# A change to a kernel

A Trainium2 kernel in raw Bass. Each change is traced through the code before it is run; then its result is given, and at the end why.

## The inputs

From the reference program:

~~~python
kernel_name = 'mk_xattn_ffn_d2_seqx_r8_df4a0a'
~~~

The reference program's inputs, by name, type and shape:

~~~text
x: float32 [64, 64, 128]
ctx_768: float32 [64, 64, 96]
mask_BxS_bf1: bool [64, 64]
mask_BxS2_bf1: bool [64, 64]
L0_xattn_Wq: float32 [128, 128]
L0_xattn_Wk: float32 [96, 128]
L0_xattn_Wv: float32 [96, 128]
L0_xattn_W_film_in: float32 [128, 256]
L0_xattn_b_film_in: float32 [256]
L0_xattn_W_film_out: float32 [128, 256]
L0_xattn_b_film_out: float32 [256]
L0_xattn_g_norm_in: float32 [128]
L0_xattn_b_norm_in: float32 [128]
L0_xattn_g_norm_out: float32 [128]
L0_xattn_b_norm_out: float32 [128]
L0_xattn_g_ffn: float32 [128]
L0_xattn_b_ffn: float32 [128]
L0_xattn_W1: float32 [128, 512]
L0_xattn_b1: float32 [512]
L0_xattn_W2: float32 [512, 128]
L0_xattn_b2: float32 [128]
L0_xattn_log_dt: float32 [128]
L0_xattn_A_re: float32 [128, 64]
L0_xattn_A_im: float32 [128, 64]
L0_xattn_C_re: float32 [128, 64]
L0_xattn_C_im: float32 [128, 64]
L0_xattn_D_skip: float32 [128]
L0_xattn_mod_gate: float32 []
L0_ffn_rw1: float32 [128, 512]
L0_ffn_rb1: float32 [512]
L0_ffn_rw2: float32 [512, 8]
L0_ffn_rb2: float32 [8]
L0_ffn_ew1: float32 [8, 128, 512]
L0_ffn_eb1: float32 [8, 512]
L0_ffn_ew2: float32 [8, 512, 128]
L0_ffn_eb2: float32 [8, 128]
L1_xattn_Wq: float32 [128, 128]
L1_xattn_bq: float32 [128]
L1_xattn_Wk: float32 [96, 128]
L1_xattn_bk: float32 [128]
L1_xattn_Wv: float32 [96, 128]
L1_xattn_bv: float32 [128]
L1_xattn_Wo: float32 [128, 128]
L1_xattn_bo: float32 [128]
L1_xattn_scale: float32 [1]
L1_ffn_Wg: float32 [8, 128]
L1_ffn_W1: float32 [8, 256, 128]
L1_ffn_b1: float32 [8, 256]
L1_ffn_A1: float32 [8, 16, 128]
L1_ffn_B1: float32 [8, 256, 16]
L1_ffn_W2: float32 [8, 128, 256]
L1_ffn_b2: float32 [8, 128]
L1_ffn_A2: float32 [8, 16, 256]
L1_ffn_B2: float32 [8, 128, 16]
L1_ffn_W3: float32 [8, 256, 128]
L1_ffn_b3: float32 [8, 256]
L1_ffn_A3: float32 [8, 16, 128]
L1_ffn_B3: float32 [8, 256, 16]
~~~

## The kernel

This version passes the check below. Parts that the changes do not touch are left out, as marked.

~~~python
from contextlib import ExitStack
import numpy as np
import concourse.bass as bass
# ... lines 4 to 9 stand in the diff
P = 128
B, T, D = 64, 64, 128
DC = 96
NT = B * T // P
TB = 4
NBLK = NT // TB
H0, DH0 = 4, 32
H1, DH1 = 16, 8
KTOP = 32
NS = 64
HID = 512
NE = 8
CAP = 512
HE = 256
R = 16
# ... lines 25 to 28 left out
ROUND = float(1.5 * 2 ** 23)
# ... lines 30 to 36 left out
class Steps:
    def __init__(self, eng, sem):
        self.eng, self.sem, self.n = eng, sem, 0
    def did(self, ins):
        ins.then_inc(self.sem, 1)
        self.n += 1
    def wait(self):
        self.eng.wait_ge(self.sem, self.n)
    def then(self, ins):
        self.did(ins)
        self.wait()
    def passed(self):
        self.eng.sem_inc(self.sem, 1)
        self.n += 1
        self.wait()
    def clear(self):
        self.wait()
        self.eng.sem_clear(self.sem)
        self.n = 0
class Chip:
    def __init__(self, nc, ctx):
        self.nc, self.ctx = nc, ctx
        self.own, self.before = [], []
    def sb(self, name, shape, dt=F32, ctx=None):
        return (ctx or self.ctx).enter_context(self.nc.sbuf_tensor(name, shape, dt))
    def ps(self, name, shape, ctx, dt=F32):
        return ctx.enter_context(self.nc.psum_tensor(name, shape, dt))
    def sem(self, name):
        self.own.append(self.nc.alloc_semaphore(name=name))
        return self.own[-1]
# ... lines 67 to 71 left out
        self.own, self.before = [], self.own
# ... lines 73 to 88 left out
def after(eng, sem, n):
    if not isinstance(n, int) or n > 0:
        eng.wait_ge(sem, n)
def wide(ap, shape):
    return ap.to_broadcast(shape)
# ... lines 94 to 123 left out
        st = C.sb("st", [P, NT, 6], ctx=ctx)
# ... lines 125 to 128 left out
        pst = C.ps("pst", [P, 512], ctx)
# ... lines 130 to 195 left out
            def _(pe):
                pe.wait_ge(s["ident"], 1)
                pe.wait_ge(s["vec"], 16 * len(VEC))
                pe.transpose(psv[:, 0:NVEC], vrow[:], G.ident[0:NVEC, 0:NVEC]).then_inc(s["vec_ps"], 1)
                pe.wait_ge(s["tmf"], 1)
                pe.transpose(pst[:, 0:NT], tmf[:], G.ident[0:NT, 0:NT]).then_inc(s["tm_ps"], 1)
# ... lines 202 to 313 left out
        xs, cs, cb = two("xs", [P, D]), two("cs", [P, DC]), two("cb", [P, DC])
# ... lines 315 to 329 left out
        loaded = [C.sem(f"att0_ctx_loaded{j}") for j in range(2)]
# ... lines 331 to 335 left out
            def _(sp):
                def rows(t):
                    return ctx_v[bass.ds(t * P, P), :]
                def slot(x):
                    a, c = x.by(2), x.by(-1)
                    if a.real():
                        after(sp, s["turned"], a.t - 1)
                        sp.dma_start(cs[a.j][:], rows(a.t)).then_inc(loaded[a.j], 16)
                    if c.real():
                        after(sp, s["u"], c.t - 1)
                        sp.dma_start(cb[c.j][:], rows(c.t)).then_inc(again[c.j], 16)
                sweep(sp, slot, *SWEEP)
# ... lines 348 to 361 left out
                        pool.tensor_copy(xs[g.j][:], G.XT[:, g.t, :]).then_inc(s["xs"], 1)
# ... lines 363 to 375 left out
                    pool.tensor_copy(xs[j][:], G.XT[:, j, :]).then_inc(s["xs"], 1)
# ... lines 377 to 492 left out
def convolution(nc, C, A, G):
    CH = 16
# ... lines 495 to 497 left out
        psy = [C.ps(f"psy{j}", [P, CH, NT], ctx) for j in range(2)]
# ... lines 499 to 503 left out
        loaded = [C.sem(f"conv_toeplitz_loaded{j}") for j in range(2)]
        with nc.Block() as block:
            @block.sync
            def _(sp):
                sp.wait_ge(s["zero"], 2)
                for g in range(NG):
                    j = g % 2
                    if g >= 2:
                        sp.wait_ge(s["y"], g - 1)
                    for b2 in range(2):
                        src = bass.AP(G.kd.tensor, g * (CH * P) + 1, [[1, T], [P, CH], [1, T]])
                        sp.dma_start(toe[j][T * b2:T * b2 + T, :, T * b2:T * b2 + T], src).then_inc(loaded[j], 16)
            @block.gpsimd
            def _(pool):
                pool.sem_inc(s["y_sum"], 2)
# ... lines 519 to 532 left out
                        pool.tensor_tensor(yn[j][:], ym[j][:], G.FO[:, :, bass.ds(g * CH + D, CH)], ALU.add).then_inc(s["step"], 1)
                        pool.wait_ge(s["step"], g + 1)
                        pool.tensor_tensor(G.XT[:, :, ch], G.XT[:, :, ch], yn[j][:], ALU.add).then_inc(s["y_sum"], 1)
# ... lines 536 to 555 left out
            def _(act):
                act.sem_inc(s["rev_sb"], 2)
                act.preload_act_table(ACT.Copy)
                with act.Fori(0, NBLK // 2) as i:
                    for j in range(2):
                        b = i * 2 + j
                        act.wait_ge(s["rev"], b + 1)
                        act.activation(G.XM[:, bass.ds(b * TB, TB), :], psr[j][:], ACT.Copy).then_inc(s["rev_sb"], 1)
            @block.vector
            def _(dve):
                dve.sem_inc(s["y_film"], 2)
                with dve.Fori(0, NG // 2) as i:
                    for j in range(2):
                        g = i * 2 + j
                        dve.wait_ge(s["y"], g + 1)
                        dve.wait_ge(s["y_sum"], g + 1)
                        dve.tensor_tensor(ym[j][:], psy[j][:].rearrange("p c b -> p b c"),
                                          G.FO[:, :, bass.ds(g * CH, CH)], ALU.mult).then_inc(s["y_film"], 1)
def normalise_rows(nc, C, G, tag, src, then=None):
    with ExitStack() as ctx:
        st = C.sb(tag + "st", [P, NT, 6], ctx=ctx)
# ... lines 577 to 582 left out
            def _(act):
                act.wait_ge(s["var"], 1)
                act.activation(root[:], var[:], ACT.Sqrt).then_inc(s["root"], 1)
            @block.vector
            def _(dve):
                step = Steps(dve, s["dve"])
                step.scratch = G.scratch[:]
                row_statistics(dve, step, src, st)
                mean_and_variance(dve, step, st, G.mean[:], var[:], tmp[:])
                dve.tensor_scalar(var[:], var[:], EPS, None, ALU.add).then_inc(s["var"], 1)
                dve.wait_ge(s["root"], 1)
                step.then(dve.reciprocal(root[:], root[:]))
                newton(dve, step, G.rstd[:], root[:], var[:], tmp[:])
                if then:
                    then(dve, step)
# ... lines 598 to 602 left out
def first_mlp(nc, C, A, G):
# ... lines 604 to 607 left out
    with ExitStack() as ctx:
        w1 = C.sb("w1", [D, HID], ctx=ctx)
        w2 = C.sb("w2", [P, HID // P, D], ctx=ctx)
        b2 = C.sb("b2", [P, D], ctx=ctx)
        xs = [C.sb(f"mlp_xs{j}", [P, TB, D], ctx=ctx) for j in range(2)]
        xf = [C.sb(f"mlp_xf{j}", [D, TB * P], ctx=ctx) for j in range(2)]
        hs = [C.sb(f"mlp_hs{j}", [P, HID // P, TB * P], ctx=ctx) for j in range(2)]
        ys = [C.sb(f"mlp_ys{j}", [P, TB, D], ctx=ctx) for j in range(2)]
        pst = C.ps("mlp_pst", [P, TB * P], ctx)
        psh = [C.ps(f"mlp_psh{c}", [P, TB * P], ctx) for c in range(4)]
        psy = [C.ps(f"mlp_psy{j}", [P, TB, D], ctx) for j in range(2)]
        s = {n: C.sem("mlp_" + n) for n in ("weights", "xs", "turned", "turned_sb", "y", "y_b", "y_sum", "dve")}
        h_ps = [C.sem(f"mlp_h_ps{c}") for c in range(4)]
        h_sb = [C.sem(f"mlp_h_sb{c}") for c in range(4)]
        with nc.Block() as block:
            @block.sync
            def _(sp):
                sp.dma_start(w1[:], A["L0_xattn_W1"]).then_inc(s["weights"], 16)
                sp.dma_start(w2[:], A["L0_xattn_W2"].rearrange("(c p) d -> p c d", p=P)).then_inc(s["weights"], 16)
                sp.dma_start(b2[:], A["L0_xattn_b2"].partition_broadcast(P)).then_inc(s["weights"], 16)
            @block.tensor
            def _(pe):
                pe.sem_inc(s["turned"], 2)
                pe.sem_inc(s["y"], 2)
                pe.wait_ge(s["weights"], 48)
                with pe.Fori(0, NBLK // 2) as i:
                    for j in range(2):
# ... lines 635 to 637 left out
                        for k in range(TB):
                            mm = pe.transpose(pst[:, k * P:(k + 1) * P], xs[j][:, k, :], G.ident[:])
# ... lines 640 to 645 left out
                        for c in range(4):
                            pe.wait_ge(h_sb[c], b + 2)
                            for k in range(TB):
                                mm = pe.matmul(psy[j][:, k, :], hs[j][:, c, k * P:(k + 1) * P], w2[:, c, :],
# ... lines 650 to 652 left out
            def _(act):
                act.preload_act_table(ACT.Gelu)
                act.sem_inc(s["turned_sb"], 1)
                for c in range(4):
                    act.sem_inc(h_sb[c], 1)
                with act.Fori(0, NBLK // 2) as i:
                    for j in range(2):
                        b = i * 2 + j
                        act.wait_ge(s["turned"], b + 3)
                        act.activation(xf[j][:], pst[:], ACT.Identity, scale=G.vec[:, gv:gv + 1],
                                       bias=G.vec[:, bv:bv + 1]).then_inc(s["turned_sb"], 1)
                        act.wait_ge(s["y"], b + 1)
                        for c in range(4):
                            act.wait_ge(h_ps[c], b + 1)
                            act.activation(hs[j][:, c, :], psh[c][:], ACT.Gelu,
                                           bias=G.vec[:, b1 + c:b1 + c + 1]).then_inc(h_sb[c], 1)
            @block.vector
            def _(dve):
                dve.sem_inc(s["y_b"], 2)
                step = Steps(dve, s["dve"])
                def give(b, j):
# ... lines 674 to 676 left out
                    dve.tensor_tensor(xs[j][:], xs[j][:], rstd, ALU.mult).then_inc(s["xs"], 1)
                    step.clear()
                def take(b, j):
                    dve.wait_ge(s["y"], b + 3)
                    dve.tensor_tensor(ys[j][:], psy[j][:], wide(b2[:].unsqueeze(1), [P, TB, D]), ALU.add).then_inc(s["y_b"], 1)
                    dve.wait_ge(s["y_b"], b + 3)
                    rows = G.XT[:, bass.ds(b * TB, TB), :]
                    dve.tensor_tensor(rows, rows, ys[j][:], ALU.add).then_inc(s["y_sum"], 1)
                dve.wait_ge(s["weights"], 48)
                give(0, 0)
                give(1, 1)
                with dve.Fori(0, NBLK // 2 - 1) as i:
# ... lines 689 to 691 left out
                take(NBLK - 2, 0)
                take(NBLK - 1, 1)
                dve.wait_ge(s["y_sum"], NBLK)
def close_first_attention(nc, C, A, G):
    with ExitStack() as ctx:
        g = C.sb("gout", [P, D], ctx=ctx)
        b = C.sb("bout", [P, D], ctx=ctx)
        loaded = C.sem("close_loaded")
        with nc.Block() as block:
            @block.sync
            def _(sp):
                sp.dma_start(g[:], A["L0_xattn_g_norm_out"].partition_broadcast(P)).then_inc(loaded, 16)
                sp.dma_start(b[:], A["L0_xattn_b_norm_out"].partition_broadcast(P)).then_inc(loaded, 16)
        def then(dve, step):
            dve.wait_ge(loaded, 32)
            full = [P, NT, D]
            XT = G.XT[:]
            step.then(dve.tensor_tensor(XT, XT, wide(G.mean[:].unsqueeze(2), full), ALU.subtract))
            step.then(dve.tensor_tensor(XT, XT, wide(G.rstd[:].unsqueeze(2), full), ALU.mult))
            step.then(dve.tensor_tensor(XT, XT, wide(g[:].unsqueeze(1), full), ALU.mult))
# ... lines 712 to 722 stand in the diff
                step = Steps(dve, s["dve"])
                with dve.Fori(0, NBLK // 2) as i:
# ... lines 725 to 735 stand in the diff
                with pe.Fori(0, NBLK // 2) as i:
                    for j in range(2):
                        b = i * 2 + j
                        pe.wait_ge(s["xs"], b + 1)
                        pe.wait_ge(s["turned_sb"], b + 1)
                        for k in range(TB):
                            mm = pe.transpose(pst[j][:, k * P:(k + 1) * P], xs[j][:, k, :], G.ident[:])
                        mm.then_inc(s["turned"], 1)
            @block.scalar
            def _(act):
                act.preload_act_table(ACT.Copy)
                act.sem_inc(s["turned_sb"], 2)
                with act.Fori(0, NBLK // 2) as i:
                    for j in range(2):
                        b = i * 2 + j
                        act.wait_ge(s["turned"], b + 3)
                        act.activation(G.XF[:, bass.ds(b * TB * P, TB * P)], pst[j][:], ACT.Copy).then_inc(s["turned_sb"], 1)
def two_largest(dve, step, C, G, lg, w, iota):
    full = [P, NT, NE]
    e, idx = w["e"], w["idx"]
    for k in range(2):
        oh = w["oh"][k]
        step.then(dve.tensor_reduce(w["m"][:, k, :], lg, AX.X, ALU.max))
        step.then(dve.tensor_tensor(e[:], lg, wide(w["m"][:, k, :].unsqueeze(2), full), ALU.is_equal))
        step.then(dve.tensor_tensor(e[:], e[:], wide(iota[:].unsqueeze(1), full), ALU.mult))
        step.then(dve.tensor_reduce(idx[:], e[:], AX.X, ALU.min))
        step.then(dve.tensor_tensor(oh[:], wide(iota[:].unsqueeze(1), full), wide(idx[:].unsqueeze(2), full), ALU.is_equal))
        if k == 0:
            step.then(dve.scalar_tensor_tensor(lg, oh[:].rearrange("p n e -> p (n e)").rearrange("p (n e) -> p n e", e=NE), TAKEN, lg, ALU.mult, ALU.add))
    step.then(dve.tensor_tensor(w["d"][:], w["m"][:, 1, :], w["m"][:, 0, :], ALU.subtract))
def weigh(dve, step, w):
# ... lines 767 to 769 left out
    full = [P, NT, NE]
    a, b = w["oh"]
    step.then(dve.tensor_tensor(w["e"][:], b[:], wide(w["p"][:, 1, :].unsqueeze(2), full), ALU.mult))
    step.then(dve.tensor_tensor(w["gate"], a[:], wide(w["p"][:, 0, :].unsqueeze(2), full), ALU.mult))
    step.then(dve.tensor_tensor(w["gate"], w["gate"], w["e"][:], ALU.add))
def routing_memory(C, ctx, tag, G):
    w = {"m": C.sb(tag + "m", [P, 2, NT], ctx=ctx), "e": C.sb(tag + "e", [P, NT, NE], ctx=ctx),
         "idx": C.sb(tag + "idx", [P, NT], ctx=ctx), "d": C.sb(tag + "d", [P, NT], ctx=ctx),
         "oh": [C.sb(tag + f"oh{k}", [P, NT, NE], ctx=ctx) for k in range(2)],
         "p": C.sb(tag + "p", [P, 2, NT], ctx=ctx), "gate": G.gate[:]}
    return w
def first_router(nc, C, A, G):
    rb1 = VEC["L0_ffn_rb1"][0]
    with ExitStack() as ctx:
        w1 = C.sb("rw1", [D, HID], ctx=ctx)
        w2 = C.sb("rw2", [P, 4, NE], ctx=ctx)
        b2 = C.sb("rb2", [P, NE], ctx=ctx)
        hs = [C.sb(f"rt_hs{j}", [P, 4, TB * P], ctx=ctx) for j in range(2)]
# ... lines 788 to 798 stand in the diff
            @block.sync
            def _(sp):
# ... lines 801 to 806 stand in the diff
                pe.wait_ge(s["weights"], 48)
                with pe.Fori(0, NBLK // 2) as i:
                    for j in range(2):
                        b = i * 2 + j
                        for c in range(4):
                            pe.wait_ge(h_sb[c], b + 1)
                            pe.matmul(psh[c][:], w1[:, c * P:(c + 1) * P], G.XF[:, bass.ds(b * TB * P, TB * P)],
                                      start=True, stop=True).then_inc(h_ps[c], 1)
                        pe.wait_ge(s["logits_sb"], b + 1)
                        for c in range(4):
                            pe.wait_ge(h_sb[c], b + 2)
                            for k in range(TB):
                                mm = pe.matmul(psl[j][:, k, :], hs[j][:, c, k * P:(k + 1) * P], w2[:, c, :],
                                               start=(c == 0 and k == 0), stop=(c == 3), skip_group_check=True)
                        mm.then_inc(s["logits"], 1)
                pe.wait_ge(s["sel"], 1)
                pe.matmul(psp[:], G.triu[:], sel[:], start=True, stop=False)
                pe.matmul(psp[:], G.ones[:], run[1][:], start=False, stop=True).then_inc(s["pos"], 1)
            @block.scalar
            def _(act):
                act.preload_act_table(ACT.Exp)
                for c in range(4):
                    act.sem_inc(h_sb[c], 1)
                with act.Fori(0, NBLK // 2) as i:
                    for j in range(2):
                        b = i * 2 + j
                        act.wait_ge(s["logits"], b + 1)
                        for c in range(4):
                            act.wait_ge(h_ps[c], b + 1)
                            act.activation(hs[j][:, c, :], psh[c][:], ACT.Relu,
                                           bias=G.vec[:, rb1 + c:rb1 + c + 1]).then_inc(h_sb[c], 1)
                act.wait_ge(s["d"], 1)
                act.activation(w["d"][:], w["d"][:], ACT.Exp).then_inc(s["exp"], 1)
            @block.vector
            def _(dve):
                dve.sem_inc(s["logits_sb"], 2)
                step = Steps(dve, s["dve"])
                dve.wait_ge(s["weights"], 48)
                with dve.Fori(0, NBLK // 2) as i:
                    for j in range(2):
                        b = i * 2 + j
                        dve.wait_ge(s["logits"], b + 3)
                        dve.tensor_tensor(lg[:, bass.ds(b * TB, TB), :], psl[j][:], wide(b2[:].unsqueeze(1), [P, TB, NE]),
                                          ALU.add).then_inc(s["logits_sb"], 1)
                dve.wait_ge(s["logits_sb"], NBLK + 2)
                two_largest(dve, step, C, G, lg[:], w, G.iota8)
                dve.sem_inc(s["d"], 1)
                step.then(dve.tensor_tensor(sel[:], w["oh"][0][:], w["oh"][1][:], ALU.add))
                dve.memset(run[0][:, 0, :], 0.0)
                step.then(dve.tensor_copy(run[0][:, 1:NT, :], sel[:, 0:NT - 1, :]))
                src, k = 0, 1
                while k < NT:
                    dve.tensor_copy(run[1 - src][:, 0:k, :], run[src][:, 0:k, :])
                    step.then(dve.tensor_tensor(run[1 - src][:, k:NT, :], run[src][:, k:NT, :], run[src][:, 0:NT - k, :], ALU.add))
                    src, k = 1 - src, 2 * k
                assert src == 1
                dve.sem_inc(s["sel"], 1)
                dve.wait_ge(s["exp"], 1)
                weigh(dve, step, w)
# ... lines 866 to 872 stand in the diff
        bd = C.sb(tag + "bd", [P, TB, D], ctx=ctx)
        pst = [C.ps(f"{tag}pst{j}", [P, P], ctx) for j in range(2)]
        psy = [C.ps(f"{tag}psy{j}", [P, TB, D], ctx) for j in range(2)]
        s = {n: C.sem(tag + n) for n in ("zero", "loaded", "gs", "turned", "turned_sb", "y", "x")}
        with nc.Block() as block:
            @block.gpsimd
            def _(pool):
# ... lines 880 to 885 stand in the diff
                for k in range(TB):
                    sp.dma_start(bd[32 * k:32 * k + NE, k, :], A[name]).then_inc(s["loaded"], 16)
            @block.tensor
            def _(pe):
                pe.sem_inc(s["turned"], 2)
                pe.wait_ge(s["loaded"], 64)
                with pe.Fori(0, NBLK // 2) as i:
                    for j in range(2):
                        b = i * 2 + j
                        pe.wait_ge(s["gs"], b + 1)
                        pe.transpose(pst[j][:], gs[j][:].rearrange("p k e -> p (k e)"), G.ident[:]).then_inc(s["turned"], 1)
                        pe.wait_ge(s["turned_sb"], b + 1)
                        pe.wait_ge(s["x"], b + 1)
                        pe.matmul(psy[j][:], gt[j][:], bd[:], start=True, stop=True).then_inc(s["y"], 1)
            @block.scalar
            def _(act):
                with act.Fori(0, NBLK // 2) as i:
                    for j in range(2):
                        b = i * 2 + j
                        act.wait_ge(s["turned"], b + 3)
                        act.activation(gt[j][:], pst[j][:], ACT.Copy).then_inc(s["turned_sb"], 1)
            @block.vector
            def _(dve):
                dve.sem_inc(s["x"], 2)
                dve.wait_ge(s["zero"], 3)
                with dve.Fori(0, NBLK // 2) as i:
                    for j in range(2):
                        b = i * 2 + j
                        dve.wait_ge(s["turned"], b + 1)
                        dve.tensor_copy(gs[j][:, :, 0:NE], G.gate[:, bass.ds(b * TB, TB), :]).then_inc(s["gs"], 1)
# ... lines 916 to 993 stand in the diff
    W = 2 * (DH1 + 1)
    with ExitStack() as ctx:
        def two(name, shape):
            return [C.sb(f"a1_{name}{j}", shape, ctx=ctx) for j in range(2)]
        wq, wk, wv, wo = (C.sb("a1_w" + n, [k, D], ctx=ctx) for n, k in (("q", D), ("k", DC), ("v", DC), ("o", D)))
        bo = C.sb("a1_bo", [P, D], ctx=ctx)
        sca = C.sb("a1_scale", [P, 1], ctx=ctx)
        bqs = C.sb("a1_bqs", [P, 1], ctx=ctx)
# ... lines 1002 to 1008 left out
        psx = C.ps("a1_psx", [P, 512], ctx)
        pss = [C.ps(f"a1_pss{h}", [P, 2, 512], ctx) for h in range(2)]
        psp = [C.ps(f"a1_psp{h}", [P, 4, P], ctx) for h in range(2)]
        pso = C.ps("a1_pso", [P, 512], ctx)
        s = {n: C.sem("a1_" + n) for n in (
            "weights", "ready", "zero", "c2", "qk", "qk_sb", "v", "v_sb", "scores", "scores_sb", "exp",
            "turned", "turned_sb", "o", "o_sb", "o_turned", "of", "y", "x", "dve", "pool")}
        with nc.Block() as block:
            SWEEP = (-2, 3, 29, NT + 1)
            @block.sync
            def _(sp):
                for dst, name in ((wq, "Wq"), (wk, "Wk"), (wv, "Wv"), (wo, "Wo")):
                    sp.dma_start(dst[:], A["L1_xattn_" + name]).then_inc(s["weights"], 16)
                sp.dma_start(bo[:], A["L1_xattn_bo"].partition_broadcast(P)).then_inc(s["weights"], 16)
                sp.dma_start(sca[:], A["L1_xattn_scale"].partition_broadcast(P)).then_inc(s["weights"], 16)
            @block.gpsimd
            def _(pool):
                step = Steps(pool, s["pool"])
                step.then(pool.memset(m4[:], 1.0))
                for g in range(4):
                    rows = m4[32 * g:32 * g + 32, :]
                    step.then(pool.affine_select(out=rows, in_=rows, compare_op=ALU.is_ge, fill=0.0,
                                                 base=0, pattern=[[-DH1, HG]], channel_multiplier=1))
                    step.then(pool.affine_select(out=rows, in_=rows, compare_op=ALU.is_ge, fill=0.0,
                                                 base=DH1 - 1, pattern=[[DH1, HG]], channel_multiplier=-1))
# ... lines 1034 to 1040 left out
                pool.sem_inc(s["zero"], 1)
                def slot(x):
# ... lines 1043 to 1050 left out
            def _(pe):
                pe.wait_ge(s["weights"], 96)
                def scores(g, half):
# ... lines 1054 to 1059 left out
                    for b in range(2):
                        for h in range(2):
                            rows = slice(64 * half + 32 * h, 64 * half + 32 * h + 32)
                            mm = pe.matmul(pss[half][T * b:T * b + T, h, 0:HG * T], qt[j][rows, T * b:T * b + T],
                                           kb[j][rows, b, :, :], start=True, stop=True)
                    mm.then_inc(s["scores"], 1)
                def slot(x):
# ... lines 1067 to 1077 left out
                    if g.real():
                        pe.wait_ge(s["c2"], g.t + 1)
                        after(pe, s["v_sb"], g.t)
                        for b in range(2):
                            mm = pe.matmul(psx[:, 256 + P * b:256 + P * b + P], c2[g.j][:, b, :, :], wv[:], start=True, stop=True)
# ... lines 1083 to 1190 left out
        lg = C.sb("g1_lg", [P, NT, NE], ctx=ctx)
# ... lines 1192 to 1197 left out
            def _(sp):
                sp.dma_start(wg[:], A["L1_ffn_Wg"]).then_inc(s["wg"], 16)
            @block.tensor
            def _(pe):
                pe.sem_inc(s["logits"], 2)
                pe.wait_ge(s["wg"], 16)
                pe.transpose(psw[:], wg[:], G.ident[0:NE, 0:NE]).then_inc(s["wg_ps"], 1)
                pe.wait_ge(s["wg_sb"], 1)
                with pe.Fori(0, NBLK // 2) as i:
                    for j in range(2):
                        b = i * 2 + j
                        pe.wait_ge(s["xl"], b + 1)
                        pe.wait_ge(s["logits_sb"], b + 1)
                        for k in range(TB):
                            mm = pe.matmul(psl[j][:, k, :], xl[j][:, k * P:(k + 1) * P], wgt[:], start=True, stop=True)
                        mm.then_inc(s["logits"], 1)
            @block.scalar
            def _(act):
                act.preload_act_table(ACT.Exp)
                act.wait_ge(s["wg_ps"], 1)
                act.activation(wgt[:], psw[:], ACT.Copy).then_inc(s["wg_sb"], 1)
                with act.Fori(0, NBLK // 2) as i:
                    for j in range(2):
                        b = i * 2 + j
                        act.wait_ge(s["logits"], b + 1)
                        act.activation(xl[j][:], G.XF[:, bass.ds(b * TB * P, TB * P)], ACT.Copy).then_inc(s["xl"], 1)
                act.wait_ge(s["d"], 1)
                act.activation(w["d"][:], w["d"][:], ACT.Exp).then_inc(s["exp"], 1)
            @block.vector
            def _(dve):
                dve.sem_inc(s["logits_sb"], 2)
# ... lines 1229 to 1233 left out
                        dve.tensor_copy(lg[:, bass.ds(b * TB, TB), :], psl[j][:]).then_inc(s["logits_sb"], 1)
# ... lines 1235 to 1239 left out
def second_experts(nc, C, A, G):
    b1i, b3i = VEC["L1_ffn_b1"][0], VEC["L1_ffn_b3"][0]
    NC = HE // P
    with ExitStack() as ctx:
# ... lines 1244 to 1253 left out
        w2 = two("w2", [P, NC, D])
# ... lines 1255 to 1259 left out
        psh = [[C.ps(f"e1_ps{m}{c}", [P, TB * P], ctx) for c in range(NC)] for m in (1, 3)]
        psy = [C.ps(f"e1_psy{j}", [P, TB, D], ctx) for j in range(2)]
        s = {n: C.sem("e1_" + n) for n in ("bt", "bt_sb", "w13", "w13_sb", "w2", "w2_sb", "hh", "y", "y_sum")}
        loaded = [C.sem(f"e1_weights{j}") for j in range(2)]
        h_ps = [[C.sem(f"e1_h{m}_ps{c}") for c in range(NC)] for m in (1, 3)]
# ... lines 1265 to 1267 left out
        with nc.Block() as block:
            @block.sync
            def _(sp):
                for e in range(NE):
                    j = e % 2
                    if e >= 2:
                        sp.wait_ge(s["w2"], e - 1)
                    for m, (W, Bn, An) in enumerate((("W1", "B1", "A1"), ("W3", "B3", "A3"))):
                        sp.dma_start(wr[j][:, m, :, :], A["L1_ffn_" + W][e].rearrange("(c p) d -> p c d", p=P)).then_inc(loaded[j], 16)
                        sp.dma_start(br[j][:, m, :, :], A["L1_ffn_" + Bn][e].rearrange("(c p) r -> p c r", p=P)).then_inc(loaded[j], 16)
                        sp.dma_start(ar[j][:, m, :], A["L1_ffn_" + An][e]).then_inc(loaded[j], 16)
                    sp.dma_start(w2r[j][:], A["L1_ffn_W2"][e]).then_inc(loaded[j], 16)
                    sp.dma_start(b2r[j][:], A["L1_ffn_B2"][e]).then_inc(loaded[j], 16)
                    sp.dma_start(a2[j][:], A["L1_ffn_A2"][e]).then_inc(loaded[j], 16)
            @block.tensor
            def _(pe):
                pe.sem_inc(s["y"], 2)
                def fold(e, j):
# ... lines 1286 to 1294 left out
                    for m in range(2):
                        for c in range(NC):
# ... lines 1297 to 1299 left out
                            mm = pe.matmul(o, ar[j][:, m, :], bt[j][:, k, :], start=False, stop=True)
                    mm.then_inc(s["w13"], 1)
                    pe.wait_ge(s["w13_sb"], e + 1)
                    for c in range(NC):
                        o = psb[:, c * D:(c + 1) * D]
                        pe.matmul(o, w2r[j][:, c * P:(c + 1) * P], G.ident[:], start=True, stop=False)
                        mm = pe.matmul(o, a2[j][:, c * P:(c + 1) * P], bt[j][:, 2 * NC, :], start=False, stop=True)
                    mm.then_inc(s["w2"], 1)
                for e in range(NE):
                    ej = e % 2
                    fold(e, ej)
                    pe.wait_ge(s["w2_sb"], e + 1)
                    with pe.Fori(0, NBLK // 2) as i:
                        for j in range(2):
# ... lines 1314 to 1321 left out
                            for c in range(NC):
                                pe.wait_ge(hh_sb[c], n + 2)
                                for k in range(TB):
                                    mm = pe.matmul(psy[j][:, k, :], hh[j][:, c, k * P:(k + 1) * P], w2[ej][:, c, :],
# ... lines 1326 to 1328 left out
            def _(act):
                act.preload_act_table(ACT.Silu)
                for e in range(NE):
                    ej = e % 2
# ... lines 1333 to 1338 left out
                    act.activation(w2[ej][:].rearrange("p c d -> p (c d)"), psb[:, 0:NC * D], ACT.Copy).then_inc(s["w2_sb"], 1)
                    with act.Fori(0, NBLK // 2) as i:
                        for j in range(2):
                            n = i * 2 + (e * NBLK + j)
                            for c in range(NC):
                                k = b1i + NC * e + c
                                act.wait_ge(h_ps[0][c], n + 1)
                                act.activation(sg[j][:, c, :], psh[0][c][:], ACT.Silu, bias=G.vec[:, k:k + 1]).then_inc(silu[c], 1)
            @block.vector
            def _(dve):
                for c in range(NC):
                    dve.sem_inc(hh_sb[c], 1)
                dve.sem_inc(s["y_sum"], 2)
                def take(b, n, e, j):
                    dve.wait_ge(s["y"], n + 3)
                    if e > 0:
                        dve.wait_ge(s["y_sum"], n + 3 - NBLK)
                    for k in range(TB):
                        row = G.X[:, bass.ds(b * TB + k, 1), :].rearrange("p a d -> p (a d)")
                        gate = G.gate[:, bass.ds(b * TB + k, 1), e:e + 1].rearrange("p a e -> p (a e)")
                        st = dve.scalar_tensor_tensor(row, psy[j][:, k, :], gate, row, ALU.mult, ALU.add)
                    st.then_inc(s["y_sum"], 1)
                for e in range(NE):
                    with dve.Fori(0, NBLK // 2) as i:
                        for j in range(2):
                            b = i * 2 + j
                            n = i * 2 + (e * NBLK + j)
                            dve.wait_ge(s["y"], n + 1)
                            for c in range(NC):
                                k = b3i + NC * e + c
                                dve.wait_ge(h_ps[1][c], n + 1)
                                dve.wait_ge(silu[c], n + 1)
                                dve.scalar_tensor_tensor(hh[j][:, c, :], psh[1][c][:], G.vec[:, k:k + 1], sg[j][:, c, :],
                                                         ALU.add, ALU.mult).then_inc(hh_sb[c], 1)
                            take(b, n, e, j)
def store(nc, C, G):
    done = C.sem("stored")
    ov = G.out.rearrange("(n b) t d -> (b t) n d", b=2)
    with nc.Block() as block:
        @block.sync
        def _(sp):
            for k in range(4):
                sp.dma_start(ov[:, 8 * k:8 * k + 8, :], G.X[:, 8 * k:8 * k + 8, :]).then_inc(done, 16)
            sp.wait_ge(done, 64)
class Globals:
    pass
def program(nc, A, out, last=99):
# ... lines 1386 to 1391 stand in the diff
        G.ctxT = C.sb("ctxT", [DC, B * T])
        G.ident = C.sb("ident", [P, P])
        G.triu = C.sb("triu", [P, P])
        G.ones = C.sb("ones", [P, P])
        G.onesrow = C.sb("onesrow", [1, P])
        G.iota8 = C.sb("iota8", [P, NE])
        G.vec = C.sb("vec", [P, NVEC])
        G.tmask = C.sb("tmask", [P, NT])
        G.mg = C.sb("mg", [P, 1])
        G.dt = C.sb("dt", [P, 1])
        G.mean = C.sb("mean", [P, NT])
        G.rstd = C.sb("rstd", [P, NT])
        G.rstd2 = C.sb("rstd2", [P, NT])
        G.scratch = C.sb("scratch", [P, 8])
# ... lines 1406 to 1415 left out
            G.frow = C.sb("frow", [1, 512], ctx=early)
            setup(nc, C, A, G)
            C.end_phase()
            if last >= 1:
                first_attention(nc, C, A, G)
                C.end_phase()
            if last >= 2:
                convolution(nc, C, A, G)
                C.end_phase()
# ... lines 1425 to 1430 stand in the diff
            if last >= 4:
                close_first_attention(nc, C, A, G)
# ... lines 1433 to 1445 stand in the diff
            if last >= 7:
                normalise_rows(nc, C, G, "ln2_", G.X)
                C.end_phase()
                turn_rows(nc, C, G, "turn2_")
                C.end_phase()
                second_attention(nc, C, A, G)
                C.end_phase()
            if last >= 8:
                normalise_rows(nc, C, G, "ln3_", G.X)
                C.end_phase()
                turn_rows(nc, C, G, "turn3_")
# ... lines 1457 to 1459 left out
            if last >= 9:
                add_gated_biases(nc, C, A, G, "gb1_", "L1_ffn_b2")
# ... lines 1462 to 1466 left out
_OUT = ((B, T, D), "float32")
# ... lines 1468 to 1480 left out
~~~

## The check

Each version is built for the chip and then run in the instruction-level simulator with its race detector on. The run must end, and the outputs must be finite and agree with the reference within bounds. A version can fail by a data race, a semaphore race, a deadlock, NaN or inf, wrong values, a read of memory that it has not written, or a refusal by the build. The simulator fills memory that was never written with NaN and refuses most reads of bytes that still belong to an earlier tile.

## Change 1, to the kernel above

~~~diff
--- before.py
+++ after.py
@@ -4,6 +4,8 @@
 from concourse import mybir
 F32 = mybir.dt.float32
 U8 = mybir.dt.uint8
+I32 = mybir.dt.int32
+U32 = mybir.dt.uint32
 ALU = mybir.AluOpType
 ACT = mybir.ActivationFunctionType
 AX = mybir.AxisListType
@@ -712,11 +714,11 @@
             step.then(dve.tensor_tensor(XT, XT, wide(b[:].unsqueeze(1), full), ALU.add))
             step.then(dve.tensor_tensor(G.X[:], G.X[:], XT, ALU.add))
         normalise_rows(nc, C, G, "ln_out_", G.XT, then)
-def turn_rows(nc, C, G, tag):
+def turn_rows(nc, C, G, tag, keep=False):
     with ExitStack() as ctx:
         xs = [C.sb(f"{tag}xs{j}", [P, TB, D], ctx=ctx) for j in range(2)]
         pst = [C.ps(f"{tag}pst{j}", [P, TB * P], ctx) for j in range(2)]
-        s = {n: C.sem(tag + n) for n in ("xs", "turned", "turned_sb", "dve")}
+        s = {n: C.sem(tag + n) for n in ("xs", "kept", "turned", "turned_sb", "dve")}
         with nc.Block() as block:
             @block.vector
             def _(dve):
@@ -725,11 +727,22 @@
                     for j in range(2):
                         b = i * 2 + j
                         dve.wait_ge(s["turned"], b + 1)
+                        if keep:
+                            dve.wait_ge(s["kept"], b + 1)
                         mean = wide(G.mean[:, bass.ds(b * TB, TB)].unsqueeze(2), [P, TB, D])
                         rstd = wide(G.rstd[:, bass.ds(b * TB, TB)].unsqueeze(2), [P, TB, D])
                         step.then(dve.tensor_tensor(xs[j][:], G.X[:, bass.ds(b * TB, TB), :], mean, ALU.subtract))
                         dve.tensor_tensor(xs[j][:], xs[j][:], rstd, ALU.mult).then_inc(s["xs"], 1)
                         step.clear()
+            if keep:
+                @block.gpsimd
+                def _(pool):
+                    pool.sem_inc(s["kept"], 2)
+                    with pool.Fori(0, NBLK // 2) as i:
+                        for j in range(2):
+                            b = i * 2 + j
+                            pool.wait_ge(s["xs"], b + 1)
+                            pool.tensor_copy(G.XT[:, bass.ds(b * TB, TB), :], xs[j][:]).then_inc(s["kept"], 1)
             @block.tensor
             def _(pe):
                 pe.sem_inc(s["turned"], 2)
@@ -788,11 +801,14 @@
         lg = C.sb("rt_lg", [P, NT, NE], ctx=ctx)
         sel = C.sb("rt_sel", [P, NT, NE], ctx=ctx)
         run = [C.sb(f"rt_run{k}", [P, NT, NE], ctx=ctx) for k in range(2)]
+        base = C.sb("rt_base", [P, NE], ctx=ctx)
+        spare = C.sb("rt_spare", [P, 2], dt=I32, ctx=ctx)
+        zeros = C.sb("rt_zeros", [P, 4, 2 * D], ctx=ctx)
         w = routing_memory(C, ctx, "rt_", G)
         psh = [C.ps(f"rt_psh{c}", [P, TB * P], ctx) for c in range(4)]
         psl = [C.ps(f"rt_psl{j}", [P, TB, NE], ctx) for j in range(2)]
         psp = C.ps("rt_psp", [P, NT, NE], ctx)
-        s = {n: C.sem("rt_" + n) for n in ("weights", "logits", "logits_sb", "d", "exp", "sel", "pos", "dve")}
+        s = {n: C.sem("rt_" + n) for n in ("weights", "logits", "logits_sb", "d", "exp", "sel", "pos", "dve", "spare", "zeros", "cleared")}
         h_ps = [C.sem(f"rt_h_ps{c}") for c in range(4)]
         h_sb = [C.sem(f"rt_h_sb{c}") for c in range(4)]
         with nc.Block() as block:
@@ -801,6 +817,16 @@
                 sp.dma_start(w1[:], A["L0_ffn_rw1"]).then_inc(s["weights"], 16)
                 sp.dma_start(w2[:], A["L0_ffn_rw2"].rearrange("(c p) e -> p c e", p=P)).then_inc(s["weights"], 16)
                 sp.dma_start(b2[:], A["L0_ffn_rb2"].partition_broadcast(P)).then_inc(s["weights"], 16)
+                sp.wait_ge(s["zeros"], 1)
+                z = zeros[:].rearrange("p a d -> p (a d)")
+                for k in range(NE * CAP // P // 8):
+                    sp.dma_start(G.slots_in[k * 8 * P:(k + 1) * 8 * P, :].rearrange("(p r) d -> p (r d)", p=P), z).then_inc(s["cleared"], 16)
+                sp.dma_start(G.slots_out[NE * CAP:NE * CAP + P, :], z[:, 0:D]).then_inc(s["cleared"], 16)
+                sp.wait_ge(s["cleared"], (NE * CAP // P // 8 + 1) * 16)
+            @block.gpsimd
+            def _(pool):
+                pool.memset(zeros[:], 0.0).then_inc(s["zeros"], 1)
+                pool.iota(spare[:, 0:1], pattern=[[0, 1]], base=NE * CAP, channel_multiplier=1).then_inc(s["spare"], 1)
             @block.tensor
             def _(pe):
                 pe.sem_inc(s["logits"], 2)
@@ -866,7 +892,23 @@
                 dve.wait_ge(s["pos"], 1)
                 step.then(dve.tensor_scalar(w["e"][:], psp[:], float(CAP), None, ALU.is_lt))
                 step.then(dve.tensor_tensor(G.gate[:], G.gate[:], w["e"][:], ALU.mult))
-def add_gated_biases(nc, C, A, G, tag, name):
+                dve.wait_ge(s["spare"], 1)
+                step.did(dve.tensor_copy(spare[:, 1:2].bitcast(F32), spare[:, 0:1]))
+                step.then(dve.tensor_scalar(base[:], G.iota8[:], float(CAP), float(NE * CAP), ALU.mult, ALU.add))
+                step.then(dve.tensor_tensor(sel[:], psp[:], wide(base[:].unsqueeze(1), [P, NT, NE]), ALU.add))
+                sp1 = spare[:, 1:2].bitcast(F32)
+                for k in range(2):
+                    oh = w["oh"][k]
+                    step.then(dve.tensor_tensor(lg[:], oh[:], sel[:], ALU.mult))
+                    step.then(dve.tensor_reduce(w["m"][:, 0, :], lg[:], AX.X, ALU.add))
+                    step.then(dve.tensor_tensor(lg[:], oh[:], w["e"][:], ALU.mult))
+                    step.then(dve.tensor_reduce(w["m"][:, 1, :], lg[:], AX.X, ALU.add))
+                    step.did(dve.tensor_tensor(G.prob[:, k, :], w["p"][:, k, :], w["m"][:, 1, :], ALU.mult))
+                    step.then(dve.tensor_scalar(w["m"][:, 0, :], w["m"][:, 0, :], sp1, None, ALU.subtract))
+                    step.then(dve.tensor_tensor(w["m"][:, 0, :], w["m"][:, 0, :], w["m"][:, 1, :], ALU.mult))
+                    step.then(dve.tensor_scalar(w["m"][:, 0, :], w["m"][:, 0, :], sp1, None, ALU.add))
+                    step.then(dve.tensor_copy(G.slot[:, k, :], w["m"][:, 0, :]))
+def add_gated_biases(nc, C, A, G, tag, name, beside=None):
     with ExitStack() as ctx:
         gs = [C.sb(f"{tag}gs{j}", [P, TB, 32], ctx=ctx) for j in range(2)]
         gt = [C.sb(f"{tag}gt{j}", [P, P], ctx=ctx) for j in range(2)]
@@ -880,6 +922,8 @@
                 pool.memset(bd[:], 0.0).then_inc(s["zero"], 1)
                 for j in range(2):
                     pool.memset(gs[j][:], 0.0).then_inc(s["zero"], 1)
+                if beside:
+                    beside(pool)
             @block.sync
             def _(sp):
                 sp.wait_ge(s["zero"], 1)
@@ -916,78 +960,118 @@
                         dve.wait_ge(s["y"], b + 1)
                         rows = G.X[:, bass.ds(b * TB, TB), :]
                         dve.tensor_tensor(rows, rows, psy[j][:], ALU.add).then_inc(s["x"], 1)
+def send_rows(C, G):
+    sent = C.sem("rows_sent")
+    def send(pool):
+        for t in range(NT):
+            for k in range(2):
+                pool.indirect_dma_start(G.slots_in, bass.IndirectOffsetOnAxis(ap=G.slot[:, k, t:t + 1], axis=0),
+                                        G.XT[:, t, :], None).then_inc(sent, 16)
+        pool.wait_ge(sent, 2 * NT * 16)
+    return send
 def first_experts(nc, C, A, G):
     eb1 = VEC["L0_ffn_eb1"][0]
+    S = CAP // P
+    Q = 4
     with ExitStack() as ctx:
         w1 = [C.sb(f"ew1{j}", [D, HID], ctx=ctx) for j in range(2)]
         w2 = [C.sb(f"ew2{j}", [P, 4, D], ctx=ctx) for j in range(2)]
-        hs = [C.sb(f"ex_hs{j}", [P, 4, TB * P], ctx=ctx) for j in range(2)]
-        psh = [C.ps(f"ex_psh{c}", [P, TB * P], ctx) for c in range(4)]
-        psy = [C.ps(f"ex_psy{j}", [P, TB, D], ctx) for j in range(2)]
-        s = {n: C.sem("ex_" + n) for n in ("y", "y_sum")}
+        xr = [C.sb(f"ex_rows{j}", [P, S, D], ctx=ctx) for j in range(2)]
+        xt = [C.sb(f"ex_turned{j}", [D, CAP], ctx=ctx) for j in range(2)]
+        hs = [C.sb(f"ex_hs{j}", [P, 4, CAP], ctx=ctx) for j in range(2)]
+        ys = [C.sb(f"ex_ys{j}", [P, S, D], ctx=ctx) for j in range(2)]
+        gathered = [G.XT[:], G.XF[:].rearrange("p (n d) -> p n d", d=D)]
+        psh = [C.ps(f"ex_psh{c}", [P, CAP], ctx) for c in range(4)]
+        pst = C.ps("ex_pst", [P, CAP], ctx)
+        psy = [C.ps(f"ex_psy{j}", [P, S, D], ctx) for j in range(2)]
+        s = {n: C.sem("ex_" + n) for n in ("turned", "turned_sb", "y", "y_sb", "summed")}
         h_ps = [C.sem(f"ex_h_ps{c}") for c in range(4)]
         h_sb = [C.sem(f"ex_h_sb{c}") for c in range(4)]
         loaded = [C.sem(f"ex_weights{j}") for j in range(2)]
+        rows = [C.sem(f"ex_rows_loaded{j}") for j in range(2)]
+        kept = [C.sem(f"ex_kept{j}") for j in range(2)]
+        fetched = [C.sem(f"ex_fetched{q}") for q in range(Q)]
+        slots_in = G.slots_in[0:NE * CAP, :].rearrange("(e k p) d -> e p k d", p=P, k=S)
+        slots_out = G.slots_out[0:NE * CAP, :].rearrange("(e k p) d -> e p k d", p=P, k=S)
         with nc.Block() as block:
             @block.sync
             def _(sp):
                 for e in range(NE):
                     j = e % 2
                     if e >= 2:
-                        sp.wait_ge(s["y"], 2 + NBLK * (e - 1))
+                        sp.wait_ge(s["y"], e - 1)
+                    sp.dma_start(xr[j][:], slots_in[e]).then_inc(rows[j], 16)
                     sp.dma_start(w1[j][:], A["L0_ffn_ew1"][e]).then_inc(loaded[j], 16)
                     sp.dma_start(w2[j][:], A["L0_ffn_ew2"][e].rearrange("(c p) d -> p c d", p=P)).then_inc(loaded[j], 16)
+                    if e >= 2:
+                        sp.wait_ge(s["y_sb"], e - 1)
+                        sp.dma_start(slots_out[e - 2], ys[j][:]).then_inc(kept[j], 16)
+                for e in (NE - 2, NE - 1):
+                    sp.wait_ge(s["y_sb"], e + 1)
+                    sp.dma_start(slots_out[e], ys[e % 2][:]).then_inc(kept[e % 2], 16)
+            @block.gpsimd
+            def _(pool):
+                for j in range(2):
+                    pool.wait_ge(kept[j], NE // 2 * 16)
+                for t in range(NT):
+                    for k in range(2):
+                        pool.indirect_dma_start(gathered[k][:, t, :], None, G.slots_out,
+                                                bass.IndirectOffsetOnAxis(ap=G.slot[:, k, t:t + 1], axis=0)
+                                                ).then_inc(fetched[t // (NT // Q)], 16)
             @block.tensor
             def _(pe):
-                pe.sem_inc(s["y"], 2)
+                def turn(e):
+                    pe.wait_ge(rows[e % 2], (e // 2 + 1) * 16)
+                    after(pe, s["turned_sb"], e)
+                    for k in range(S):
+                        mm = pe.transpose(pst[:, k * P:(k + 1) * P], xr[e % 2][:, k, :], G.ident[:])
+                    mm.then_inc(s["turned"], 1)
+                turn(0)
                 for e in range(NE):
-                        ej = e % 2
-                        pe.wait_ge(loaded[ej], (e // 2 + 1) * 32)
-                        with pe.Fori(0, NBLK // 2) as i:
-                            for j in range(2):
-                                b = i * 2 + j
-                                n = i * 2 + (e * NBLK + j)
-                                for c in range(4):
-                                    pe.wait_ge(h_sb[c], n + 1)
-                                    pe.matmul(psh[c][:], w1[ej][:, c * P:(c + 1) * P], G.XF[:, bass.ds(b * TB * P, TB * P)],
-                                              start=True, stop=True).then_inc(h_ps[c], 1)
-                                pe.wait_ge(s["y_sum"], n + 1)
-                                for c in range(4):
-                                    pe.wait_ge(h_sb[c], n + 2)
-                                    for k in range(TB):
-                                        mm = pe.matmul(psy[j][:, k, :], hs[j][:, c, k * P:(k + 1) * P], w2[ej][:, c, :],
-                                                       start=(c == 0 and k == 0), stop=(c == 3), skip_group_check=True)
-                                mm.then_inc(s["y"], 1)
+                    j = e % 2
+                    pe.wait_ge(loaded[j], (e // 2 + 1) * 32)
+                    pe.wait_ge(s["turned_sb"], e + 1)
+                    for c in range(4):
+                        after(pe, h_sb[c], e)
+                        pe.matmul(psh[c][:], w1[j][:, c * P:(c + 1) * P], xt[j][:], start=True, stop=True).then_inc(h_ps[c], 1)
+                    if e + 1 < NE:
+                        turn(e + 1)
+                    after(pe, s["y_sb"], e - 1)
+                    for c in range(4):
+                        pe.wait_ge(h_sb[c], e + 1)
+                        for k in range(S):
+                            mm = pe.matmul(psy[j][:, k, :], hs[j][:, c, k * P:(k + 1) * P], w2[j][:, c, :],
+                                           start=(c == 0 and k == 0), stop=(c == 3), skip_group_check=True)
+                    mm.then_inc(s["y"], 1)
             @block.scalar
             def _(act):
                 act.preload_act_table(ACT.Relu)
-                for c in range(4):
-                    act.sem_inc(h_sb[c], 1)
                 for e in range(NE):
-                    with act.Fori(0, NBLK // 2) as i:
-                        for j in range(2):
-                            n = i * 2 + (e * NBLK + j)
-                            act.wait_ge(s["y"], n + 1)
-                            for c in range(4):
-                                act.wait_ge(h_ps[c], n + 1)
-                                k = eb1 + 4 * e + c
-                                act.activation(hs[j][:, c, :], psh[c][:], ACT.Relu, bias=G.vec[:, k:k + 1]).then_inc(h_sb[c], 1)
+                    after(act, s["y"], e - 1)
+                    for c in range(4):
+                        act.wait_ge(h_ps[c], e + 1)
+                        v = eb1 + 4 * e + c
+                        act.activation(hs[e % 2][:, c, :], psh[c][:], ACT.Relu, bias=G.vec[:, v:v + 1]).then_inc(h_sb[c], 1)
             @block.vector
             def _(dve):
-                dve.sem_inc(s["y_sum"], 2)
+                def keep_rows(e):
+                    dve.wait_ge(s["y"], e + 1)
+                    after(dve, kept[e % 2], e // 2 * 16)
+                    dve.tensor_copy(ys[e % 2][:], psy[e % 2][:]).then_inc(s["y_sb"], 1)
                 for e in range(NE):
-                    with dve.Fori(0, NBLK // 2) as i:
-                        for j in range(2):
-                            b = i * 2 + j
-                            n = i * 2 + (e * NBLK + j)
-                            dve.wait_ge(s["y"], n + 3)
-                            if e > 0:
-                                dve.wait_ge(s["y_sum"], n + 2 - NBLK + 1)
-                            for k in range(TB):
-                                row = G.X[:, bass.ds(b * TB + k, 1), :].rearrange("p a d -> p (a d)")
-                                gate = G.gate[:, bass.ds(b * TB + k, 1), e:e + 1].rearrange("p a e -> p (a e)")
-                                st = dve.scalar_tensor_tensor(row, psy[j][:, k, :], gate, row, ALU.mult, ALU.add)
-                            st.then_inc(s["y_sum"], 1)
+                    dve.wait_ge(s["turned"], e + 1)
+                    dve.tensor_copy(xt[e % 2][:], pst[:]).then_inc(s["turned_sb"], 1)
+                    if e > 0:
+                        keep_rows(e - 1)
+                keep_rows(NE - 1)
+                for q in range(Q):
+                    dve.wait_ge(fetched[q], NT // Q * 2 * 16)
+                    for k in range(2):
+                        for t in range(q * NT // Q, (q + 1) * NT // Q):
+                            row = G.X[:, t, :]
+                            m = dve.scalar_tensor_tensor(row, gathered[k][:, t, :], G.prob[:, k, t:t + 1], row, ALU.mult, ALU.add)
+                        m.then_inc(s["summed"], 1)
+                        dve.wait_ge(s["summed"], 2 * q + k + 1)
 def second_attention(nc, C, A, G):
     bqi, bki, bvi = (VEC["L1_xattn_" + n][0] for n in ("bq", "bk", "bv"))
     HG = 4
@@ -1386,6 +1470,8 @@
     with ExitStack() as ctx:
         C, G = Chip(nc, ctx), Globals()
         G.kd = nc.dram_tensor("s4d_kernel", (D, P), F32, kind="Internal").ap()
+        G.slots_in = nc.dram_tensor("slots_in", (NE * CAP + P, D), F32, kind="Internal").ap()
+        G.slots_out = nc.dram_tensor("slots_out", (NE * CAP + P, D), F32, kind="Internal").ap()
         G.out = out
         G.X = C.sb("X", [P, NT, D])
         G.XT = C.sb("XT", [P, NT, D])
@@ -1425,6 +1511,8 @@
         with ExitStack() as late:
             G.XF = C.sb("XF", [D, B * T], ctx=late)
             G.gate = C.sb("gate", [P, NT, NE], ctx=late)
+            G.slot = C.sb("slot", [P, 2, NT], dt=U32, ctx=late)
+            G.prob = C.sb("prob", [P, 2, NT], ctx=late)
             if last >= 3:
                 first_mlp(nc, C, A, G)
                 C.end_phase()
@@ -1433,13 +1521,13 @@
                 C.end_phase()
                 normalise_rows(nc, C, G, "ln1_", G.X)
                 C.end_phase()
-                turn_rows(nc, C, G, "turn1_")
+                turn_rows(nc, C, G, "turn1_", keep=True)
                 C.end_phase()
             if last >= 5:
                 first_router(nc, C, A, G)
                 C.end_phase()
             if last >= 6:
-                add_gated_biases(nc, C, A, G, "gb0_", "L0_ffn_eb2")
+                add_gated_biases(nc, C, A, G, "gb0_", "L0_ffn_eb2", send_rows(C, G))
                 C.end_phase()
                 first_experts(nc, C, A, G)
                 C.end_phase()
~~~

### Trace

1. The diff, in order:
- Dtypes I32 and U32 are added.
- `turn_rows` gains `keep`, semaphore `kept` and a Pool copy of `xs[j]` into `G.XT`.
- `first_router` gains `base`, `spare`, `zeros`, three semaphores, DMAs that zero `slots_in` and the spare rows of `slots_out`, and DVE code that makes `G.slot` and `G.prob`.
- `add_gated_biases` gains `beside`, which is `send_rows`: 64 scatters counted on `rows_sent`.
- `first_experts` is rewritten. It loads rows per expert, turns them, runs two matmul layers, stores to `slots_out`, gathers into XT and XF, and sums into X.
- `program` adds two DRAM tensors, `G.slot`, `G.prob` and the new arguments.

2. `turn_rows`. Pool starts with `pool.sem_inc(s["kept"], 2)`, and DVE waits `kept >= b + 1`. At b=0 and b=1 the seed suffices. At b=2 the wait is for 3, so copy 0 out of `xs[0]` is done before DVE rewrites it. At b=7 it is for 8, so copies 0 to 5 are done. Pool waits `xs >= b + 1`, which the DVE multiply raises on completion. `step.clear()` touches only the DVE semaphore. XT was last read by `G.X[:], G.X[:], XT` in an earlier block. All operands are SBUF, as Pool requires.

3. Router zero fill. `zeros` is 128 by 1024 fp32. NE*CAP//P//8 = 4 DMAs of 1024 rows cover rows 0 to 4095, and "(p r) d -> p (r d)" gives 128 by 1024, which matches. One more DMA writes `slots_out` rows 4096 to 4223. SP waits `zeros >= 1` before reading and `cleared >= 80` for five DMAs, which is the full count. The Trainium skill's page on DMA says only the full total means that all data landed. That closes it. The spare rows of `slots_in` stay unwritten, but `G.slots_in[0:NE*CAP, :]` never reads them.

4. Are the names `rt_spare` and `rt_zeros` illegal for both a tensor and a semaphore? The kernel before had tensor and semaphore `rt_d`, and `rt_sel` as well, so the two name spaces accept it.

5. Slot arithmetic. `base = iota8*512 + 4096`. Is that out of range? `two_largest` multiplies the equality mask by iota and takes the minimum, so iota must be negative on every candidate and smallest on the first: e - 8 fits. Its filling lines are left out. With e - 8, base is 512e. The sum `psp + base` uses one PSUM and one SBUF input. Its write to `sel` follows `wait_ge(s["pos"], 1)`, raised by the second matmul, and matmuls complete in order. Counts are small integers, exact in fp32.

6. The k loop. `m0` becomes the slot and `m1` the kept flag. `(m0 - sp1)*m1 + sp1` yields either the slot or 4096+p. `sp1` comes from Pool's iota after `wait_ge(s["spare"], 1)`. The `did` copy is covered by the following `then`, since its wait counts both. The `did` write of `prob` reads `m1` while the next instruction writes only `m0`; the following `then` waits for both. At k=1, `m1` is rewritten after that. `tensor_copy` to U32 converts exact integers. `spare[:, 1:2]` bitcast is 4-byte on both sides. `w["e"]` holds the kept mask throughout.

7. Scatter. XT tile t, partition p is the same token as X, and `G.slot[:, k, t:t+1]` has one index per partition. Within one DMA, are indices unique? Kept slots of one expert have distinct positions, and dropped tokens go to 4096+p, distinct by p. The warning about duplicate indices in one DMA is therefore met.

8. Across DMAs: 4096 tokens times 2 choices is 8192 assignments, against 4096 slots, so at least 4096 are dropped onto 128 spare rows. Spare rows of `slots_in` are thus written by several scatters, and Pool waits only at the end with `pool.wait_ge(sent, 2 * NT * 16)`. The Trainium skill's DMA page says two DMAs through the same engine are not ordered in their writes. No consumer reads these rows, so values cannot go wrong. Whether the detector reports overlapping indirect writes from a single Pool queue is not shown by the printed lines. This remains a live risk, not a finding about values. Kept rows are disjoint, and the wait for 1024 = 64*16 is the full count.

9. `beside(pool)` runs after the three memsets, so SP and DVE get `zero` before Pool waits for `sent`; nothing on the other engines needs Pool afterwards. `send_rows(C, G)` allocates its semaphore after the preceding `end_phase`, so it belongs to this phase.

10. `first_experts` space. PSUM: `psh` 4 banks, `pst` 1, `psy` 2, total 7 of 8. SBUF grows by `xr`, `xt`, `ys`, 12 KiB in this phase, while no allocation replaces the shared XT and XF. The full sum cannot be formed, but attention phases and the early scope are different lifetimes, and growth here is small against 208 KiB.

11. SP and PE. For e=2 SP waits `y >= 1`, so expert 0's second layer is complete; PE order puts its turn and first layer earlier, freeing `xr[0]`, `w1[0]` and `w2[0]`. PE waits `rows[0] >= 32` for e=2, with one load per parity in flight, and `loaded[0] >= 64` with two per expert. For e=7 these are 64 and 128. `turn(e)` waits `turned_sb >= e`, so `pst` has been copied out for e-1. `xt[j]` is rewritten only after `turned >= e+1`, which follows expert e-2's first layer on PE.

12. ACT and PSUM. `psh[c]` for e waits `h_sb[c] >= e`, the ACT read for e-1. `hs[j]` waits `y >= e-1`, the second layer of e-2. `psy[j]` waits `y_sb >= e-1`, the DVE copy of e-2. `start=(c == 0 and k == 0)` clears the whole bank's bits, so the other three k regions overwrite at c=0 and then accumulate, as the PSUM page describes.

13. Is there a cycle through stores? SP at e waits `y_sb >= e-1`, which DVE raises in its iteration e-1 after `turned >= e`, from `turn(e-1)`, whose rows SP issued in iteration e-1. At e=2, DVE needs `turn(1)` and `y >= 1`; both have their loads. DVE's `kept` wait for e=2 is 16, the store of expert 0 issued in SP's iteration 2; DVE performs it in iteration 3, after rows 3. At the end, experts 6 and 7 are stored after `y_sb >= 7` and 8. The cycle does not exist.

14. Gather. Pool waits `kept[j] >= 64`, four stores each, so every `slots_out` row has landed; spare rows hold zeros from step 3. Each `fetched[q]` receives 8*2*16 = 256, exactly what DVE awaits. XT's scatter reads ended in the previous phase, and XF's router reads earlier still. The XF view has 32*128 = 4096 columns. DVE adds distinct rows for one k, then waits `summed >= 2q + k + 1` before touching the same rows. Only the eighth instruction increments; the queue is strict FIFO and the wait gives its completion, the form `take` also uses. `prob` is zero for dropped choices and the rows are zero, so nothing non-finite enters.

15. Against the reference: XT and XF both carry (x - mean)*rstd; the biases stay in `add_gated_biases` with the masked gate, and `prob` carries the same mask. The sum is the old one without zero terms.

16. Weighing. No certain failure was met. The riskiest new access is the set of scatters sharing spare rows, from one queue, closed for every reader by `pool.wait_ge(sent, 2 * NT * 16)` but not between writers. The main alternative is therefore a reported data race; a pass is the likelier outcome.

Verdict before the run: it passes the check (chance of passing: 69 in 100).

### Result

The version failed with a data race.

~~~text
RaceCondition: Single-core race (core 0)
WRITE(slots_in) without proper synchronization with prior op WRITE(slots_in) that updates rows_sent to 144, but this WRITE only waited on rows_sent >= 0. Both are SDMA packets (numbered per (queue, engine) ring, over the whole run, in the order their producers registered them): prior is packet #8 on SWDGE queue 0 (qPoolDynamic) engine 8; current is packet #9 on SWDGE queue 0 (qPoolDynamic) engine 8: same ring (engine 8), but no packet from #8 up to (not including) #9 carries DMB or WB, and a bit on the later packet itself orders nothing before it. Remedy: DMB or WB on the earlier packet (or on [cut]
Prior Instruction I-3096 :  PL DMACopy out=[dt.float32@slots_in_set:[[128, 4224], [1, 128]]] in=[dt.float32@XT_set+512:[[4096, 128], [1, 128]], dt.uint32@slot_set+4:[[64, 128], [1, 1]], R[Pool_last_index_3094]] queue=qPoolDynamic mode=Copy oob_is_err=True cce_op=AluOpType.bypass single_packet=False ant_dge_precooked=False  update:S[rows_sent]+=16
Current Instruction I-3099 :  PL DMACopy out=[dt.float32@slots_in_set:[[128, 4224], [1, 128]]] in=[dt.float32@XT_set+512:[[4096, 128], [1, 128]], dt.uint32@slot_set+36:[[64, 128], [1, 1]], R[Pool_last_index_3097]] queue=qPoolDynamic mode=Copy oob_is_err=True cce_op=AluOpType.bypass single_packet=False ant_dge_precooked=False  update:S[rows_sent]+=16
~~~

## Trying a fix

Step 8 found it. Packets #8 and #9 on engine 8 are the t=4 scatters of `slot` columns 4 and 36, k=0 and k=1. The prior one brings `rows_sent` to 144, which the later never awaits. Every scatter needs a full-count wait before the next.

~~~diff
--- before.py
+++ after.py
@@ -968,5 +968,5 @@
                 pool.indirect_dma_start(G.slots_in, bass.IndirectOffsetOnAxis(ap=G.slot[:, k, t:t + 1], axis=0),
                                         G.XT[:, t, :], None).then_inc(sent, 16)
-        pool.wait_ge(sent, 2 * NT * 16)
+                pool.wait_ge(sent, (2 * t + k + 1) * 16)
     return send
 def first_experts(nc, C, A, G):
~~~

Scatter number 2t+k+1 must reach its full count before Pool issues the next, so all writes to a shared spare row are ordered on every engine; the last wait is still 1024. Only one scatter increments `rows_sent` at a time, and nothing it waits for depends on another engine. The gathers write disjoint tiles and only read shared rows, so they need no such wait. The remaining risk is a later fault in `first_experts`, which the run had not reached. Chance of passing: 87 in 100.

The patched version passed the check.

The run confirms that a full-count wait between scatters removes the reported race; it was not run on a chip. The patch cures the fault but adds more order than needed, giving up all overlap among the 64 scatters. "Every scatter needs a full-count wait" is too wide: only writes to one spare row need order, and kept rows are disjoint. No value that the program reads changes with the patch, since nothing reads the spare rows of `slots_in`. Separate spare rows for each scatter are another place to mend. They need a different spare index for each `t` and `k`, where `sp1` now gives one per partition. With `G.slot` kept for both scatters and gathers, they also need more rows in both `slots_in` and `slots_out`, because the gathers then read `slots_out` at the same indices, and the added rows of `slots_out` must be zeroed too.

## Why change 1 failed

The rule is from the Trainium skill's page on DMA: two DMAs through the same engine are not ordered in their writes, and nothing orders DMAs across engines; a wait for the first one's full count does. Before the change these lines needed no such wait: there was no `slots_in` and no scatter, and the experts read `G.XF`, written in an earlier block.

On a chip only unread spare rows would be affected: the experts read `G.slots_in[0:NE * CAP, :]`, so only the checker objects.

The trace in hindsight. Step 8 stopped short. It found the shared rows, the missing wait and the page's rule, then closed with "This remains a live risk, not a finding about values", leaving open whether the detector reports it. The stated check fails a version for a data race, whatever the values, and the message shows that two unordered writes count as one.

The step's own count was enough. With at least 4096 drops on 128 rows, and at most one write per spare row in any scatter, several scatters must write one row. The failing version had only one wait, after all 64; the patched version has one after each.

Step 16 says rightly that the wait closes the accesses for every reader "but not between writers"; its errors are "No certain failure was met" and the pass it calls likelier, since the count in step 8 makes overlapping unordered writes certain. The waits of 80, 1024, 64 and 256 and the seven PSUM banks hold.

To carry over. When a scatter sends discarded rows to a shared dump area, count the drops against its rows and look for a semaphore wait between scatters that can write the same row. Overlapping unordered DMA writes fail this checker even if no one reads those rows.
